# A change to a kernel

A Trainium2 kernel in raw Bass. Each change is traced through the code before it is run; then its result is given, and at the end why.

## The inputs

From the reference program:

~~~python
kernel_name = 'mk_decoder_postln_d1_seqx_r2_d1cd95'
~~~

The reference program's inputs, by name, type and shape:

~~~text
x: float32 [4, 1024, 512]
ctx_1024: float32 [4, 1024, 512]
L0_attn_wq: float32 [512, 1024]
L0_attn_wk: float32 [512, 1024]
L0_attn_wv: float32 [512, 1024]
L0_attn_wo: float32 [1024, 512]
L0_attn_rel_emb: float32 [32, 16]
L0_xattn_Wq: float32 [512, 512]
L0_xattn_bq: float32 [512]
L0_xattn_Wk: float32 [512, 512]
L0_xattn_bk: float32 [512]
L0_xattn_Wv: float32 [512, 512]
L0_xattn_bv: float32 [512]
L0_xattn_Er: float32 [1024, 32]
L0_ffn_Wg: float32 [512, 16]
L0_ffn_bg: float32 [16]
L0_ffn_w1: float32 [16, 512, 512]
L0_ffn_b1: float32 [16, 1]
L0_ffn_w2: float32 [16, 512, 512]
L0_ffn_b2: float32 [16, 1]
L0_ffn_w3: float32 [16, 512, 512]
L0_ffn_b3: float32 [16, 1]
~~~

## The kernel

This version passes the check below. Parts that the changes do not touch are left out, as marked.

~~~python
from contextlib import ExitStack
import numpy as np
import concourse.bass as bass
from concourse import mybir
F32 = mybir.dt.float32
F32R = mybir.dt.float32r
U32 = mybir.dt.uint32
ALU = mybir.AluOpType
ACT = mybir.ActivationFunctionType
AX = mybir.AxisListType
P = 128
S, D = 1024, 512
DC = D // P
ST = S // P
HALF = 512
HEADS = 16
DKV = 64
PAIRS = HEADS // 2
INNER = HEADS * DKV
IC = INNER // P
BUCKETS = 32
LINE = 2 * S
TOEP = 2 * S - P
DH = 32
QUADS = HEADS * DH // P
HPQ = P // DH
VW = DH + 2
TP = 2 * ST
QG = 2 * P
GROUPS = TP // 4
XT = HPQ * ST
LEAD = 6
XSCALE = float(DH) ** -0.5
E, TOPK = 16, 128
EPS = 1e-5
BIG = 3.0e38
EXTRA = 2
WXN = 3 * DC * P + EXTRA
def decoder_layer(nc, x, xT, cT, wqkv, wo, rel, onehot, wx, bv, erT, wg, bg, w1, b1, w2, b2, w3, b3,
                  row_base, ident_in, out):
    B = x.shape[0]
    ROWS = B * E
    with ExitStack() as ctx:
        def dram(name, shape):
            return nc.dram_tensor(name, shape, F32, kind="Internal").ap()
# ... lines 46 to 51 left out
        def sem(name):
            return ctx.enter_context(nc.semaphore(name))
        psum = ctx.enter_context(nc.psum_tensor("psum", [P, 8, HALF], F32))
        SLOT = [psum[:, 0:2, :].rearrange("p a n -> p (a n)"), psum[:, 2:4, :].rearrange("p a n -> p (a n)")]
        PT = [psum[:, 4, :], psum[:, 5, :]]
        OB = [psum[:, 6, :], psum[:, 7, :]]
# ... lines 58 to 68 left out
        table_loaded = [sem("table_a_loaded"), sem("table_b_loaded")]
        xt_free = sem("xt_free")
        w_free = sem("w_free")
        wx_free = sem("wx_free")
        wo_free = sem("wo_free")
        ct_free = sem("ct_free")
        table_free = [sem("table_a_free"), sem("table_b_free")]
        proj_for_act = sem("proj_for_act")
        proj_for_dve = sem("proj_for_dve")
        v_copied = sem("v_copied")
        scores_ready = sem("scores_ready")
        rel_ready = sem("rel_ready")
        pt_for_act = sem("pt_for_act")
        pt_for_dve = sem("pt_for_dve")
        o_ready = sem("o_ready")
# ... lines 84 to 88 left out
        k_split = sem("k_split")
        q_stacked = [sem(f"q_stacked{i}") for i in range(HPQ)]
        k_stacked = [sem(f"k_stacked{i}") for i in range(HPQ)]
        q_ready = sem("q_ready")
        k_ready = sem("k_ready")
        probs_scaled = sem("probs_scaled")
        evac_by_act = sem("evac_by_act")
        evac_by_dve = sem("evac_by_dve")
        y_added = sem("y_added")
        probs_ready = sem("probs_ready")
        pt_by_act = sem("pt_by_act")
        pt_by_dve = sem("pt_by_dve")
        o_free = sem("o_free")
        norm_ready = sem("norm_ready")
        logits_copied = sem("logits_copied")
        max_ready = sem("max_ready")
        sums_inverted = sem("sums_inverted")
# ... lines 106 to 111 left out
        skew_free = sem("skew_free")
# ... lines 113 to 117 left out
        def sbp(name, shape, dt=F32):
            return ctx.enter_context(nc.sbuf_tensor(name, shape, dt))
# ... lines 120 to 133 left out
        def sb(name, shape, dt=F32):
            return attn.enter_context(nc.sbuf_tensor(name, shape, dt))
# ... lines 136 to 144 left out
        table = [sb("table_a", [P, TOEP]), sb("table_b", [P, TOEP])]
        stack = sb("stack", [P, 2 * HPQ, S], F32R)
        vt = sb("vt", [P, ST, P])
        vx = sb("vx", [P, ST, HPQ, VW])
        sc = [sb(f"sc{i}", [P, S]) for i in range(4)]
        nmax = sb("nmax", [P, 4])
# ... lines 151 to 154 left out
        psums = sb("psums", [P, 4])
        pinv = sb("pinv", [P, 4])
        big = sb("big", [P, IC, S])
# ... lines 158 to 166 left out
        HEAD = (slice(0, DKV), slice(DKV, P))
# ... lines 168 to 170 left out
        block = attn.enter_context(nc.Block())
        def width(t):
            return P * (t + 1)
        def wide_before(i):
            return (ST - 4) * (i // ST) + max(0, i % ST - 4)
        def probs_t(j):
            h, t = j % 2, j // 2
            return pts[:, 2 * (t // 2 % 2) + h, :, P * (t % 2):P * (t % 2) + P]
        OX, REL = OB[0][:, 0:VW], OB[1]
        CONSTS = [(ident[:, :], ident_in), (wg_sb[:, :, :], wg.rearrange("(c p) e -> p c e", p=P)),
# ... lines 181 to 187 left out
        NCONST = 16 * len(CONSTS)
        @block.sync
        def _(sp):
# ... lines 191 to 199 left out
            with sp.Fori(0, B) as b:
# ... lines 201 to 209 left out
                with sp.Fori(0, PAIRS) as hp:
# ... lines 211 to 216 left out
                    for i in range(2):
                        sp.wait_ge(table_free[i], 1)
                        sp.sem_inc(table_free[i], -1)
                        base = rows_d[bass.ds(2 * hp + i, 1), :, :].rearrange("a p n -> a (p n)")
                        skewed = base[:, P - 1:P - 1 + P * (LINE - 1)].rearrange("a (p n) -> (a p) n", n=LINE - 1)
                        sp.dma_start(table[i][:, :], skewed[:, 0:TOEP]).then_inc(table_loaded[i], 16)
                sp.wait_ge(ct_free, 1)
                sp.sem_inc(ct_free, -1)
                sp.dma_start(ct, cT[bass.ds(b, 1), :, :].rearrange("a p n -> (a p) n")
                             .rearrange("p (c n) -> p c n", c=DC)).then_inc(ct_loaded, 16)
                with sp.Fori(0, QUADS) as qd:
# ... lines 228 to 231 left out
                    def stack_part(parts, at, h, r, stacked):
                        sp.dma_start(stack[DH * r:DH * r + DH, at + h, :].bitcast(F32),
                                     parts[r][DH * h:DH * h + DH, :].bitcast(F32)).then_inc(stacked[h], 16)
# ... lines 235 to 244 left out
                    LAG = 2
                    for i in range(XT + LAG):
# ... lines 247 to 255 left out
                        if j >= 0:
                            w = width(j % ST)
                            sp.wait_ge(rel_stored[j % 4], 16 * (j // 4 + 1))
                            sp.sem_inc(rel_buf_free, 1)
                            sp.wait_ge(skew_free, j + 1)
                            skewed = skew_d[j, P - 1:P - 1 + P * (w - 1)].rearrange("(p n) -> p n", n=w - 1)
                            src = bass.AP(tensor=skewed.tensor, offset=skewed.offset, ap=[[w - 1, P], [1, w]])
# ... lines 263 to 279 left out
        def _(pool):
            pool.memset(vx[:, :, :, DH:VW], 1.0).then_inc(ones_set, 1)
            with pool.Fori(0, B) as b:
                with pool.Fori(0, PAIRS):
                    for k in range(TP):
                        pool.wait_ge(sums_inverted, k + 1)
                        pool.tensor_scalar(sc[k % 4][:, :], sc[k % 4][:, :], pinv[:, k % 4:k % 4 + 1], 1.0,
                                           ALU.mult, ALU.mult).then_inc(probs_scaled, 1)
                    pool.sem_inc(sums_inverted, -TP)
                with pool.Fori(0, QUADS) as qd:
                    for i in range(XT):
                        t = i % ST
                        pool.wait_ge(skew_loaded[i % 4], 16 * (i // 4 + 1))
                        last = skw[i % 4][:, P * t:P * t + P]
                        pool.affine_select(out=last, in_=last, compare_op=ALU.is_ge, fill=-BIG, base=0,
                                           pattern=[[-1, P]], channel_multiplier=1).then_inc(masked, 1)
                    for i in range(4):
                        pool.sem_inc(skew_loaded[i], -16 * (XT // 4))
        @block.scalar
        def _(act):
            def exp_tile(k, buf, n, skewed=False, sums=None):
                act.wait_ge(max_ready, k + 1)
                if skewed:
                    act.sem_inc(skew_free, 1)
                act.activation(sc[buf][:, 0:n], sc[buf][:, 0:n], ACT.Exp, bias=nmax[:, buf:buf + 1],
                               scale=-1.0, accum_out=sums).then_inc(probs_ready, 1)
            def root_of_variance():
                act.wait_ge(var_ready, 1)
                act.sem_inc(var_ready, -1)
                act.activation(root[:, :], veps[:, :], ACT.Sqrt).then_inc(root_ready, 1)
            def even_transposes():
                for t in range(0, ST, 2):
                    act.wait_ge(pt_for_act, t // 2 + 1)
                    act.copy(xt[:, :, P * t:P * t + P], PT[0].rearrange("p (c n) -> p c n", c=DC)
                             ).then_inc(pt_by_act, 1)
                act.sem_inc(pt_for_act, -(ST // 2))
            act.wait_ge(line_made, 1)
            act.copy(line_sb, psum[0:HEADS, 0:4, :]).then_inc(line_copied, 1)
            act.wait_ge(line_stored, 16)
            for h in range(HEADS):
                act.dma_start(rows_d[h], lines_d[h:h + 1, :].to_broadcast([P, LINE])).then_inc(line_stored, 16)
            act.sem_inc(rel_buf_free, 4)
            act.wait_ge(const_loaded, NCONST)
            with act.Fori(0, B):
                with act.Fori(0, PAIRS) as hp:
                    act.wait_ge(proj_for_act, 1)
                    act.copy(qf[:, :], SLOT[0]).then_inc(q_ready, 1)
                    act.wait_ge(proj_for_act, 2)
                    act.copy(vt[:, 0:4, :], PT[0].rearrange("p (t d) -> p t d", t=4)).then_inc(v_copied, 1)
                    act.sem_inc(proj_for_act, -2)
                    def copy_turned(t, h):
                        j = 2 * t + h
                        act.wait_ge(pt_for_act, j + 1)
                        act.copy(probs_t(j)[:, 0:4, :], PT[0].rearrange("p (c n) -> p c n", c=4)
                                 ).then_inc(pt_by_act, 1)
                    def store_o(g):
                        act.wait_ge(o_ready, g + 1)
                        act.copy(big[:, bass.ds(hp, 1), QG * g:QG * g + QG].rearrange("p a n -> p (a n)"),
                                 OB[g % 2][:, 0:QG]).then_inc(o_free, 1)
                    for s in range(ST + 1):
                        if s >= 1:
                            copy_turned(s - 1, 0)
                        if s < ST:
                            for h in range(2):
                                k = 2 * s + h
                                exp_tile(k, k % 4, S, sums=psums[:, k % 4:k % 4 + 1])
                                if s == ST - 1:
                                    act.sem_inc(table_free[h], 1)
                        if s >= 1:
                            copy_turned(s - 1, 1)
                        if s >= 4 and s % 2 == 0:
                            store_o((s - 4) // 2)
                    store_o(GROUPS - 1)
                    act.sem_inc(max_ready, -TP)
                    act.sem_inc(pt_for_act, -TP)
                    act.sem_inc(o_ready, -GROUPS)
                root_of_variance()
                even_transposes()
                with act.Fori(0, QUADS):
                    for n, hi in enumerate((q_hi, k_hi)):
                        act.wait_ge(proj_for_act, n + 1)
                        act.activation(hi, SLOT[n], ACT.Identity, bias=wx_sb[:, WXN - 2 + n:WXN - 1 + n]
                                       ).then_inc(hi_ready, 1)
                    act.sem_inc(proj_for_act, -2)
                    def copy_rel(i, n):
                        m = min(HALF, width(i % ST) - n)
                        if i >= XT or m <= 0:
                            return
                        act.wait_ge(rel_ready, i + wide_before(i) + n // HALF + 1)
                        if n == 0:
                            act.wait_ge(rel_buf_free, i + 1)
                        act.copy(relb[i % 4][:, n:n + m], REL[:, 0:m]).then_inc(evac_by_act, 1)
                    for i in range(LEAD):
                        copy_rel(i, 0)
                        copy_rel(i, HALF)
                    for i in range(XT + 2):
                        copy_rel(i + LEAD, 0)
                        if 1 <= i < XT + 1:
                            exp_tile(i - 1, (i - 1) % 3, width((i - 1) % ST), skewed=True)
                        copy_rel(i + LEAD, HALF)
                        j = i - 2
                        if j >= 0 and j % ST >= 4:
                            w = width(j % ST)
                            act.wait_ge(pt_for_act, wide_before(j) + 1)
                            act.copy(ptx[j % 2][:, HALF:w], PT[1][:, 0:w - HALF]).then_inc(pt_by_act, 1)
                    act.sem_inc(max_ready, -XT)
                    act.sem_inc(pt_for_act, -wide_before(XT))
# ... lines 387 to 391 left out
        def _(dve):
            def done(ins):
                ins.then_inc(dve_self, 1)
                dve.wait_ge(dve_self, 1)
                dve.sem_inc(dve_self, -1)
            def normalize_rows():
                for t in range(ST):
                    ins = dve.bn_aggr(mv[:, t, :], stats[:, t, :])
                done(ins)
                dve.tensor_scalar(veps[:, :], mv[:, :, 1], EPS, None, ALU.add).then_inc(var_ready, 1)
                dve.wait_ge(root_ready, 1)
                dve.sem_inc(root_ready, -1)
# ... lines 404 to 411 left out
            def odd_transposes():
                for t in range(1, ST, 2):
                    dve.wait_ge(pt_for_dve, t // 2 + 1)
                    dve.tensor_copy(xt[:, :, P * t:P * t + P], PT[1].rearrange("p (c n) -> p c n", c=DC)
                                    ).then_inc(pt_by_dve, 1)
                dve.sem_inc(pt_for_dve, -(ST // 2))
            dve.wait_ge(ones_set, 1)
            dve.wait_ge(const_loaded, NCONST)
            done(dve.tensor_copy(er_stack[:, :], er_raw[:, :]))
            dve.tensor_tensor(er_stack[DKV:P, :], er_raw[DKV:P, :], er_stack[DKV:P, :].bitcast(F32), ALU.subtract
                              ).then_inc(er_ready, 1)
            with dve.Fori(0, B):
                with dve.Fori(0, PAIRS):
                    dve.wait_ge(proj_for_dve, 1)
                    dve.tensor_copy(kf[:, :], SLOT[1]).then_inc(k_ready, 1)
                    dve.wait_ge(proj_for_dve, 2)
                    dve.tensor_copy(vt[:, 4:8, :], PT[1].rearrange("p (t d) -> p t d", t=4)).then_inc(v_copied, 1)
                    dve.sem_inc(proj_for_dve, -2)
                    def add_bias(t, h):
                        k = 2 * t + h
                        if t == 0:
                            dve.wait_ge(table_loaded[h], 16)
                            dve.sem_inc(table_loaded[h], -16)
                        dve.wait_ge(scores_ready, k + 1)
                        off = P * (ST - 1 - t)
                        dve.tensor_tensor_reduce(sc[k % 4][:, :], SLOT[h], table[h][:, off:off + S], -1.0,
                                                 BIG, ALU.add, ALU.min, nmax[:, k % 4:k % 4 + 1]
                                                 ).then_inc(max_ready, 1)
                    def invert_sum(t, h):
                        k = 2 * t + h
                        dve.wait_ge(probs_ready, k + 1)
                        dve.reciprocal(pinv[:, k % 4:k % 4 + 1], psums[:, k % 4:k % 4 + 1]
                                       ).then_inc(sums_inverted, 1)
                    def copy_turned(t, h):
                        j = 2 * t + h
                        dve.wait_ge(pt_for_dve, j + 1)
                        dve.tensor_copy(probs_t(j)[:, 4:8, :], PT[1].rearrange("p (c n) -> p c n", c=4)
                                        ).then_inc(pt_by_dve, 1)
                    for s in range(ST + 1):
                        if s < ST:
                            add_bias(s, 0)
                        if s >= 1:
                            copy_turned(s - 1, 0)
                        if s < ST:
                            add_bias(s, 1)
                            invert_sum(s, 0)
                        if s >= 1:
                            copy_turned(s - 1, 1)
                        if s < ST:
                            invert_sum(s, 1)
                    dve.sem_inc(scores_ready, -TP)
                    dve.sem_inc(probs_ready, -TP)
                    dve.sem_inc(pt_for_dve, -TP)
                dve.wait_ge(xr_loaded, 16)
                dve.sem_inc(xr_loaded, -16)
                for t in range(ST):
                    dve.wait_ge(y_ready, t + 1)
# ... lines 469 to 475 left out
                with dve.Fori(0, QUADS) as qd:
# ... lines 477 to 483 left out
                    for n in range(2):
                        dve.wait_ge(proj_for_dve, 1 + n)
                        for t in range(4):
                            ins = dve.tensor_tensor(
# ... lines 488 to 492 left out
                    for i in range(XT + 4):
                        if i < XT:
                            w = width(i % ST)
                            dve.wait_ge(scores_ready, i + 1)
                            dve.wait_ge(masked, i + 1)
                            dve.tensor_tensor_reduce(sc[i % 3][:, 0:w], SLOT[i % 2][:, 0:w], skw[i % 4][:, 0:w],
                                                     -XSCALE, BIG, ALU.add, ALU.min, nmax[:, i % 3:i % 3 + 1]
                                                     ).then_inc(max_ready, 1)
                        if i >= 4:
                            j = i - 4
                            h, t = j // ST, j % ST
                            dve.wait_ge(o_ready, j + 1)
                            done(dve.reciprocal(rx[:, j % 2:j % 2 + 1], OX[:, DH:DH + 1]))
                            cols = xr[:, t, bass.ds(qd * P + DH * h, DH)]
                            dve.scalar_tensor_tensor(out=cols, in0=OX[:, 0:DH], scalar=rx[:, j % 2:j % 2 + 1],
                                                     in1=cols, op0=ALU.mult, op1=ALU.add).then_inc(o_free, 1)
                        if 2 <= i < XT + 2:
                            j = i - 2
                            w = min(HALF, width(j % ST))
                            dve.wait_ge(pt_for_dve, j + 1)
                            dve.tensor_copy(ptx[j % 2][:, 0:w], PT[0][:, 0:w]).then_inc(pt_by_dve, 1)
                    done(dve.drain())
                    dve.sem_inc(scores_ready, -XT)
# ... lines 516 to 534 left out
        def _(pe):
            def transpose_rows():
                for t in range(ST):
                    pe.wait_ge(norm_ready, t + 1)
                    if t >= 2:
                        pe.wait_ge(pt_by_dve if t % 2 else pt_by_act, t // 2)
                    for c in range(DC):
                        mm = pe.transpose(PT[t % 2][:, P * c:P * c + P], xr[:, t, P * c:P * c + P], ident[:, :])
                    mm.then_inc(pt_for_dve if t % 2 else pt_for_act, 1)
                pe.wait_ge(pt_by_act, ST // 2)
                pe.wait_ge(pt_by_dve, ST // 2)
                pe.sem_inc(pt_by_act, -(ST // 2))
                pe.sem_inc(pt_by_dve, -(ST // 2))
# ... lines 548 to 555 left out
            with pe.Fori(0, B):
                pe.wait_ge(xt_loaded, 16)
                pe.sem_inc(xt_loaded, -16)
                def project_qk(a):
                    if a == 0:
                        pe.wait_ge(w_loaded, 16)
                        pe.sem_inc(w_loaded, -16)
                    for n in range(2):
                        for c in range(DC):
                            mm = pe.matmul(psum[:, 2 * a + n, :], w_sb[:, a, c, :],
                                           xt[:, c, HALF * n:HALF * n + HALF], start=(c == 0), stop=(c == DC - 1))
                    mm.then_inc((proj_for_act, proj_for_dve)[a], 1)
                def project_v(n):
                    for t in range(4):
                        tok = P * (4 * n + t)
                        for c in range(DC):
                            mm = pe.matmul(PT[n][:, P * t:P * t + P], xt[:, c, tok:tok + P],
                                           w_sb[:, 2, c, :], start=(c == 0), stop=(c == DC - 1))
                    mm.then_inc((proj_for_act, proj_for_dve)[n], 1)
                def score(t):
                    if t == 0:
                        pe.wait_ge(q_ready, 1)
                        pe.sem_inc(q_ready, -1)
                        pe.wait_ge(k_ready, 1)
                        pe.sem_inc(k_ready, -1)
                    else:
                        pe.wait_ge(max_ready, 2 * t)
                    for n in range(2):
                        for h in range(2):
                            mm = pe.matmul(psum[:, 2 * h + n, :], qf[HEAD[h], P * t:P * t + P],
                                           kf[HEAD[h], HALF * n:HALF * n + HALF], start=True, stop=True)
                            if n == 1:
                                mm.then_inc(scores_ready, 1)
                def turn(t, h):
                    j = 2 * t + h
                    if j == 0:
                        pe.wait_ge(v_copied, 2)
                        pe.sem_inc(v_copied, -2)
                        pe.sem_inc(w_free, 1)
                    pe.wait_ge(probs_scaled, j + 1)
                    for half in range(2):
                        if j >= 1:
                            pe.wait_ge((pt_by_act, pt_by_dve)[half], j)
                        for c in range(4):
                            col = P * (4 * half + c)
                            mm = pe.transpose(PT[half][:, P * c:P * c + P], sc[j % 4][:, col:col + P], ident[:, :])
                        mm.then_inc((pt_for_act, pt_for_dve)[half], 1)
                def weigh(g, half):
                    pe.wait_ge((pt_by_act, pt_by_dve)[half], 4 * g + 4)
                    if half == 0:
                        pe.wait_ge(o_free, g + 1)
                    for c in range(4 * half, 4 * half + 4):
                        for h in range(2):
                            mm = pe.matmul(OB[g % 2][HEAD[h], 0:QG], vt[:, c, HEAD[h]],
                                           pts[:, 2 * (g % 2) + h, c, :], start=(c == 0), stop=(c == ST - 1))
                    if half == 1:
                        mm.then_inc(o_ready, 1)
                def attend(more):
                    project_v(0)
                    project_v(1)
                    for s in range(ST + 1):
                        if s < ST:
                            score(s)
                        if s >= 1:
                            turn(s - 1, 0)
                        if s >= 3:
                            weigh((s - 3) // 2, (s - 3) % 2)
                        if s == ST and more:
                            pe.wait_ge(max_ready, TP)
                            project_qk(0)
                        if s >= 1:
                            turn(s - 1, 1)
                    if more:
                        project_qk(1)
                    weigh(GROUPS - 1, 0)
                    weigh(GROUPS - 1, 1)
                    pe.sem_inc(probs_scaled, -TP)
                    pe.sem_inc(pt_by_act, -TP)
                    pe.sem_inc(pt_by_dve, -TP)
                    pe.sem_inc(o_free, -GROUPS)
# ... lines 636 to 639 left out
                attend(False)
                pe.wait_ge(o_free, 2)
                pe.wait_ge(wo_loaded, 16)
                pe.sem_inc(wo_loaded, -16)
# ... lines 644 to 656 left out
                with pe.Fori(0, QUADS):
                    def project(a, src):
                        for n in range(2):
                            for c in range(DC):
                                mm = pe.matmul(psum[:, 2 * a + n, :], wxw[:, a, c, :],
                                               src[:, c, HALF * n:HALF * n + HALF], start=(c == 0), stop=(c == DC - 1))
                        return mm
                    def relative(i, n):
# ... lines 665 to 676 left out
                        pe.matmul(REL[:, 0:m], stack[:, h, P * t:P * t + P], er_stack[:, S - w + n:S - w + n + m],
                                  start=True, stop=True).then_inc(rel_ready, 1)
                    pe.wait_ge(wx_loaded, 16)
                    pe.sem_inc(wx_loaded, -16)
                    project(0, xt).then_inc(proj_for_act, 1)
                    project(1, ct).then_inc(proj_for_act, 1)
                    for n in range(2):
                        for t in range(4):
                            tok = P * (4 * n + t)
                            for c in range(DC):
                                mm = pe.matmul(PT[n][:, P * t:P * t + P], ct[:, c, tok:tok + P],
                                               wxw[:, 2, c, :], start=(c == 0), stop=(c == DC - 1))
                        mm.then_inc(proj_for_dve, 1)
                    for i in range(LEAD):
                        relative(i, 0)
                        relative(i, HALF)
                    for i in range(XT + 4):
# ... lines 694 to 697 left out
                        if i < XT:
# ... lines 699 to 705 left out
                            if 2 <= i < 4:
                                pe.wait_ge(probs_ready, i - 1)
                            if t == 0:
                                pe.wait_ge(k_stacked[h], 64)
                                pe.sem_inc(k_stacked[h], -64)
                            for n in range(0, w, HALF):
                                m = min(HALF, w - n)
                                mm = pe.matmul(SLOT[i % 2][:, n:n + m], stack[:, h, P * t:P * t + P],
                                               stack[:, HPQ + h, n:n + m], start=True, stop=True)
                            mm.then_inc(scores_ready, 1)
                        relative(i + LEAD, 0)
                        if i >= 4:
# ... lines 718 to 761 left out
        def sf(name, shape, dt=F32):
            return ffn.enter_context(nc.sbuf_tensor(name, shape, dt))
# ... lines 764 to 786 left out
        BANK = [psum[:, i, :] for i in range(8)]
# ... lines 788 to 810 left out
        def store_rows(sp, b):
            sp.wait_ge(fin_ready, b + 1)
            sp.dma_start(out[b].rearrange("(t p) d -> p t d", p=P), fin[b % 2][:, :, :]
                         ).then_inc(fin_stored[b % 2], 16)
        @block2.sync
        def _(sp):
            sp.dma_start(pr[:, :], logit_d.rearrange("b e n -> (b e) n")).then_inc(lg_loaded, 16)
            for n in range(2):
                sp.sem_inc(we_free[n], 1)
            with sp.Fori(0, E) as e:
                for n, w in enumerate((w1, w2, w3)):
                    sp.wait_ge(we_free[n], 1)
                    sp.sem_inc(we_free[n], -1)
                    sp.dma_start(w_e[n][:, :, :], w[bass.ds(e, 1), :, :].rearrange("a (c p) n -> p (a c) n", p=P)
                                 ).then_inc(we_loaded[n], 16)
            sp.wait_ge(experts_done, 1)
            for b in range(B):
                if b >= 2:
                    sp.wait_ge(fin_stored[b % 2], 16 * (b // 2))
                sp.dma_start(fin[b % 2][:, :, :], y_d[b * S:b * S + S, :].rearrange("(t p) d -> p t d", p=P)
                             ).then_inc(fin_loaded[b % 2], 16)
                if b >= 1:
                    store_rows(sp, b - 1)
            store_rows(sp, B - 1)
            for i in range(min(2, B)):
                sp.wait_ge(fin_stored[i], 16 * ((B + 1 - i) // 2))
        @block2.gpsimd
        def _(pool):
            def gather(e):
                pool.tensor_copy(idx_g[:, :], rows[:, :, bass.ds(e, 1)].rearrange("p b a -> p (b a)")
                                 ).then_inc(idx_copied, 1)
                pool.wait_ge(idx_copied, 1)
                pool.sem_inc(idx_copied, -1)
                for b in range(B):
                    pool.indirect_dma_start(tok[:, b, :], None, x2_d,
                                            bass.IndirectOffsetOnAxis(ap=idx_g[:, b:b + 1], axis=0)
                                            ).then_inc(gathered[b], 16)
            pool.wait_ge(picks_done, 1)
            gather(0)
            pool.sem_inc(oute_free, 1)
            with pool.Fori(0, E) as e:
                pool.wait_ge(tok_free, 1)
                pool.sem_inc(tok_free, -1)
                pool.tensor_copy(idx_s[:, :], idx_g[:, :]).then_inc(idx_copied, 1)
                pool.wait_ge(idx_copied, 1)
                pool.sem_inc(idx_copied, -1)
                gather(e + 1)
                pool.wait_ge(oute_ready, 1)
                pool.sem_inc(oute_ready, -1)
                for b in range(B):
                    pool.indirect_dma_start(y_d, bass.IndirectOffsetOnAxis(ap=idx_s[:, b:b + 1], axis=0),
                                            oute[:, b, :], None, compute_op=ALU.add).then_inc(scattered[b], 16)
                for b in range(B):
                    pool.wait_ge(scattered[b], 16 * (e + 1))
                pool.sem_inc(oute_free, 1)
            for b in range(B):
                pool.wait_ge(gathered[b], 16 * (E + 1))
            pool.sem_inc(experts_done, 1)
        @block2.scalar
        def _(act):
            act.wait_ge(row_max_ready, 1)
            act.activation(pr[:, :], pr[:, :], ACT.Exp, bias=rmax[:, :], accum_out=rsum[:, :]
                           ).then_inc(row_exp_ready, 1)
            for b in range(B):
                act.wait_ge(fin_var, b + 1)
                act.activation(froot[:, b % 2, :], fve[:, b % 2, :], ACT.Sqrt).then_inc(fin_root, 1)
        @block2.vector
        def _(dve):
            def done(ins):
                ins.then_inc(dve_self, 1)
                dve.wait_ge(dve_self, 1)
                dve.sem_inc(dve_self, -1)
# ... lines 883 to 903 left out
            NT = B * P
# ... lines 905 to 946 left out
        def _(pe):
            pe.wait_ge(picked, 1)
            pe.transpose(BANK[0][:, 0:ROWS], row_no[:, :], ident[0:ROWS, 0:ROWS])
            pe.transpose(BANK[1][:, 0:ROWS], top[:, :], ident[0:ROWS, 0:ROWS]).then_inc(picks_turned, 1)
            NT = B * P
            with pe.Fori(0, E) as e:
                for b in range(B):
                    pe.wait_ge(gathered[b], 16 * (e + 1))
                for c in range(DC):
                    pe.wait_ge(bank_empty, c + 1)
                    for b in range(B):
                        mm = pe.transpose(BANK[c][:, P * b:P * b + P], tok[:, b, P * c:P * c + P], ident[:, :])
                    mm.then_inc(bank_full, 1)
                for layer in range(2):
                    src = (tokT, hid[0])[layer]
                    for o in range(DC):
                        pe.wait_ge(bank_empty, DC * (layer + 1) + o + 1)
                        if o == 0:
                            pe.wait_ge(bank_empty, 8 + DC * (layer + 1))
                            pe.wait_ge(we_loaded[layer], 16)
                            pe.sem_inc(we_loaded[layer], -16)
                            pe.sem_inc((tok_free, we_free[0])[layer], 1)
                        for c in range(DC):
                            mm = pe.matmul(BANK[4 * (1 - layer) + o][:, 0:NT], w_e[layer][:, c, P * o:P * o + P],
                                           src[:, c, :], start=(c == 0), stop=(c == DC - 1))
                        mm.then_inc(bank_full, 1)
                    if layer == 0:
                        pe.sem_inc(we_free[2], 1)
                pe.wait_ge(bank_empty, 8 + 3 * DC)
                pe.sem_inc(we_free[1], 1)
                pe.wait_ge(we_loaded[2], 16)
                pe.sem_inc(we_loaded[2], -16)
                for b in range(B):
                    for c in range(DC):
                        mm = pe.matmul(BANK[4 + b], hid[1][:, c, P * b:P * b + P], w_e[2][:, c, :],
                                       start=(c == 0), stop=(c == DC - 1))
                    mm.then_inc(bank_full, 1)
                pe.sem_inc(bank_empty, -(3 * DC + B))
        ffn.close()
_BUCKETS, _FAR = 32, 128
def _bucket_of_distance():
    rel = np.arange(-(S - 1), S + 1)
    n, half = np.abs(rel), _BUCKETS // 2
    exact = half // 2
    far = exact + (np.log(np.maximum(n, 1).astype(np.float32) / np.float32(exact))
                   / np.float32(np.log(_FAR / exact)) * np.float32(half - exact)).astype(np.int32)
    bucket = (rel > 0) * half + np.where(n < exact, n, np.minimum(far, half - 1))
    return (np.arange(_BUCKETS)[:, None] == bucket[None, :]).astype(np.float32)
def kernel(**inputs):
# ... lines 996 to 999 left out
    def columns(t):
        return t.reshape(nb, S, DC, P).transpose(0, 3, 2, 1).reshape(nb, P, DC * S)
    def chunks(w, groups):
        return w.reshape(DC, P, groups, P).transpose(2, 1, 0, 3)
# ... lines 1004 to 1015 left out
    for name, v in arrays.items():
        v = np.ascontiguousarray(v)
        feeds[f"{name}_dram"] = v
        aps[name] = nc.dram_tensor(f"{name}_dram", v.shape, mybir.dt.from_np(v.dtype), kind="ExternalInput").ap()
    out = nc.dram_tensor("out_dram", (nb, S, D), F32, kind="ExternalOutput").ap()
# ... lines 1021 to 1024 left out
~~~

## The check

Each version is built for the chip and then run in the instruction-level simulator with its race detector on. The run must end, and the outputs must be finite and agree with the reference within bounds. A version can fail by a data race, a semaphore race, a deadlock, NaN or inf, wrong values, a read of memory that it has not written, or a refusal by the build. The simulator fills memory that was never written with NaN and refuses most reads of bytes that still belong to an earlier tile. The race detector takes semaphore waits and drains, with what follows from them, as order. Queue order serves between TensorE's matmuls and transposes, except in the row-tile case below; on another engine it does not order a compute instruction's write after an earlier compute instruction's read, whatever the distance. It also counts as data races, when nothing orders them, two engines on one PSUM bank and 32-partition quadrant, reads included; two matmuls from different row tiles of one tiling mode into one bank and quadrant; and two Pool instructions in which different Q7 cores both read or both write the same 16 partitions, the cores being counted from each operand's start partition. A wait on an engine's compute instruction covers its earlier compute instructions. Most reads of SBUF or PSUM bytes last written under another tensor's name are refused, padding included.

## Change 1, to the kernel above

~~~diff
--- before.py
+++ after.py
@@ -73,9 +73,14 @@
         wo_free = sem("wo_free")
         ct_free = sem("ct_free")
         table_free = [sem("table_a_free"), sem("table_b_free")]
+        q_projected = sem("q_projected")
+        k_projected = sem("k_projected")
+        v_for_act = sem("v_for_act")
+        v_for_dve = sem("v_for_dve")
         proj_for_act = sem("proj_for_act")
         proj_for_dve = sem("proj_for_dve")
-        v_copied = sem("v_copied")
+        v_by_act = sem("v_by_act")
+        v_by_dve = sem("v_by_dve")
         scores_ready = sem("scores_ready")
         rel_ready = sem("rel_ready")
         pt_for_act = sem("pt_for_act")
@@ -89,6 +94,7 @@
         k_split = sem("k_split")
         q_stacked = [sem(f"q_stacked{i}") for i in range(HPQ)]
         k_stacked = [sem(f"k_stacked{i}") for i in range(HPQ)]
+        slot_read = sem("slot_read")
         q_ready = sem("q_ready")
         k_ready = sem("k_ready")
         probs_scaled = sem("probs_scaled")
@@ -297,10 +303,9 @@
                         pool.sem_inc(skew_loaded[i], -16 * (XT // 4))
         @block.scalar
         def _(act):
-            def exp_tile(k, buf, n, skewed=False, sums=None):
+            def exp_tile(k, buf, n, release, sums=None):
                 act.wait_ge(max_ready, k + 1)
-                if skewed:
-                    act.sem_inc(skew_free, 1)
+                act.sem_inc(release, 1)
                 act.activation(sc[buf][:, 0:n], sc[buf][:, 0:n], ACT.Exp, bias=nmax[:, buf:buf + 1],
                                scale=-1.0, accum_out=sums).then_inc(probs_ready, 1)
             def root_of_variance():
@@ -321,38 +326,51 @@
             act.sem_inc(rel_buf_free, 4)
             act.wait_ge(const_loaded, NCONST)
             with act.Fori(0, B):
-                with act.Fori(0, PAIRS) as hp:
-                    act.wait_ge(proj_for_act, 1)
+                def copy_q():
+                    act.wait_ge(q_projected, 1)
+                    act.sem_inc(q_projected, -1)
                     act.copy(qf[:, :], SLOT[0]).then_inc(q_ready, 1)
-                    act.wait_ge(proj_for_act, 2)
-                    act.copy(vt[:, 0:4, :], PT[0].rearrange("p (t d) -> p t d", t=4)).then_inc(v_copied, 1)
-                    act.sem_inc(proj_for_act, -2)
-                    def copy_turned(t, h):
-                        j = 2 * t + h
-                        act.wait_ge(pt_for_act, j + 1)
-                        act.copy(probs_t(j)[:, 0:4, :], PT[0].rearrange("p (c n) -> p c n", c=4)
-                                 ).then_inc(pt_by_act, 1)
-                    def store_o(g):
-                        act.wait_ge(o_ready, g + 1)
-                        act.copy(big[:, bass.ds(hp, 1), QG * g:QG * g + QG].rearrange("p a n -> p (a n)"),
-                                 OB[g % 2][:, 0:QG]).then_inc(o_free, 1)
-                    for s in range(ST + 1):
-                        if s >= 1:
-                            copy_turned(s - 1, 0)
-                        if s < ST:
-                            for h in range(2):
-                                k = 2 * s + h
-                                exp_tile(k, k % 4, S, sums=psums[:, k % 4:k % 4 + 1])
-                                if s == ST - 1:
-                                    act.sem_inc(table_free[h], 1)
-                        if s >= 1:
-                            copy_turned(s - 1, 1)
-                        if s >= 4 and s % 2 == 0:
-                            store_o((s - 4) // 2)
-                    store_o(GROUPS - 1)
+                def copy_turned(t, h):
+                    j = 2 * t + h
+                    act.wait_ge(pt_for_act, j + 1)
+                    act.copy(probs_t(j)[:, 0:4, :], PT[0].rearrange("p (c n) -> p c n", c=4)).then_inc(pt_by_act, 1)
+                def store_o(hp, g):
+                    act.wait_ge(o_ready, g + 1)
+                    act.copy(big[:, bass.ds(hp, 1), QG * g:QG * g + QG].rearrange("p a n -> p (a n)"),
+                             OB[g % 2][:, 0:QG]).then_inc(o_free, 1)
+                def exponentials(t):
+                    for h in range(2):
+                        k = 2 * t + h
+                        exp_tile(k, k % 4, S, release=slot_read, sums=psums[:, k % 4:k % 4 + 1])
+                        if t == ST - 1:
+                            act.sem_inc(table_free[h], 1)
+                def soften(hp, more):
+                    exponentials(0)
+                    act.wait_ge(v_for_act, 1)
+                    act.sem_inc(v_for_act, -1)
+                    act.copy(vt[:, 0:4, :], PT[0].rearrange("p (t d) -> p t d", t=4)).then_inc(v_by_act, 1)
+                    exponentials(1)
+                    copy_turned(0, 0)
+                    copy_turned(0, 1)
+                    for t in range(2, ST):
+                        copy_turned(t - 1, 0)
+                        exponentials(t)
+                        copy_turned(t - 1, 1)
+                        if t >= 4 and t % 2 == 0:
+                            store_o(hp, (t - 4) // 2)
+                    store_o(hp, GROUPS - 2)
+                    if more:
+                        copy_q()
+                    copy_turned(ST - 1, 0)
+                    copy_turned(ST - 1, 1)
+                    store_o(hp, GROUPS - 1)
                     act.sem_inc(max_ready, -TP)
                     act.sem_inc(pt_for_act, -TP)
                     act.sem_inc(o_ready, -GROUPS)
+                copy_q()
+                with act.Fori(0, PAIRS - 1) as pair:
+                    soften(pair, True)
+                soften(PAIRS - 1, False)
                 root_of_variance()
                 even_transposes()
                 with act.Fori(0, QUADS):
@@ -375,7 +393,7 @@
                     for i in range(XT + 2):
                         copy_rel(i + LEAD, 0)
                         if 1 <= i < XT + 1:
-                            exp_tile(i - 1, (i - 1) % 3, width((i - 1) % ST), skewed=True)
+                            exp_tile(i - 1, (i - 1) % 3, width((i - 1) % ST), release=skew_free)
                         copy_rel(i + LEAD, HALF)
                         j = i - 2
                         if j >= 0 and j % ST >= 4:
@@ -421,47 +439,62 @@
             dve.tensor_tensor(er_stack[DKV:P, :], er_raw[DKV:P, :], er_stack[DKV:P, :].bitcast(F32), ALU.subtract
                               ).then_inc(er_ready, 1)
             with dve.Fori(0, B):
-                with dve.Fori(0, PAIRS):
-                    dve.wait_ge(proj_for_dve, 1)
+                def copy_k():
+                    dve.wait_ge(k_projected, 1)
+                    dve.sem_inc(k_projected, -1)
                     dve.tensor_copy(kf[:, :], SLOT[1]).then_inc(k_ready, 1)
-                    dve.wait_ge(proj_for_dve, 2)
-                    dve.tensor_copy(vt[:, 4:8, :], PT[1].rearrange("p (t d) -> p t d", t=4)).then_inc(v_copied, 1)
-                    dve.sem_inc(proj_for_dve, -2)
-                    def add_bias(t, h):
-                        k = 2 * t + h
-                        if t == 0:
-                            dve.wait_ge(table_loaded[h], 16)
-                            dve.sem_inc(table_loaded[h], -16)
-                        dve.wait_ge(scores_ready, k + 1)
-                        off = P * (ST - 1 - t)
-                        dve.tensor_tensor_reduce(sc[k % 4][:, :], SLOT[h], table[h][:, off:off + S], -1.0,
-                                                 BIG, ALU.add, ALU.min, nmax[:, k % 4:k % 4 + 1]
-                                                 ).then_inc(max_ready, 1)
-                    def invert_sum(t, h):
-                        k = 2 * t + h
-                        dve.wait_ge(probs_ready, k + 1)
-                        dve.reciprocal(pinv[:, k % 4:k % 4 + 1], psums[:, k % 4:k % 4 + 1]
-                                       ).then_inc(sums_inverted, 1)
-                    def copy_turned(t, h):
-                        j = 2 * t + h
-                        dve.wait_ge(pt_for_dve, j + 1)
-                        dve.tensor_copy(probs_t(j)[:, 4:8, :], PT[1].rearrange("p (c n) -> p c n", c=4)
-                                        ).then_inc(pt_by_dve, 1)
-                    for s in range(ST + 1):
-                        if s < ST:
-                            add_bias(s, 0)
-                        if s >= 1:
-                            copy_turned(s - 1, 0)
-                        if s < ST:
-                            add_bias(s, 1)
-                            invert_sum(s, 0)
-                        if s >= 1:
-                            copy_turned(s - 1, 1)
-                        if s < ST:
-                            invert_sum(s, 1)
+                def add_bias(t, h):
+                    k = 2 * t + h
+                    if t == 0:
+                        dve.wait_ge(table_loaded[h], 16)
+                        dve.sem_inc(table_loaded[h], -16)
+                    dve.wait_ge(scores_ready, k + 1)
+                    off = P * (ST - 1 - t)
+                    dve.tensor_tensor_reduce(sc[k % 4][:, :], SLOT[h], table[h][:, off:off + S], -1.0,
+                                             BIG, ALU.add, ALU.min, nmax[:, k % 4:k % 4 + 1]
+                                             ).then_inc(max_ready, 1)
+                def invert_sum(t, h):
+                    k = 2 * t + h
+                    dve.wait_ge(probs_ready, k + 1)
+                    dve.reciprocal(pinv[:, k % 4:k % 4 + 1], psums[:, k % 4:k % 4 + 1]
+                                   ).then_inc(sums_inverted, 1)
+                def copy_turned(t, h):
+                    j = 2 * t + h
+                    dve.wait_ge(pt_for_dve, j + 1)
+                    dve.tensor_copy(probs_t(j)[:, 4:8, :], PT[1].rearrange("p (c n) -> p c n", c=4)
+                                    ).then_inc(pt_by_dve, 1)
+                def add_biases(more):
+                    add_bias(0, 0)
+                    add_bias(0, 1)
+                    invert_sum(0, 0)
+                    invert_sum(0, 1)
+                    add_bias(1, 0)
+                    add_bias(1, 1)
+                    invert_sum(1, 0)
+                    dve.wait_ge(v_for_dve, 1)
+                    dve.sem_inc(v_for_dve, -1)
+                    dve.tensor_copy(vt[:, 4:8, :], PT[1].rearrange("p (t d) -> p t d", t=4)).then_inc(v_by_dve, 1)
+                    copy_turned(0, 0)
+                    invert_sum(1, 1)
+                    copy_turned(0, 1)
+                    for t in range(2, ST):
+                        add_bias(t, 0)
+                        copy_turned(t - 1, 0)
+                        add_bias(t, 1)
+                        invert_sum(t, 0)
+                        copy_turned(t - 1, 1)
+                        invert_sum(t, 1)
+                    copy_turned(ST - 1, 0)
+                    if more:
+                        copy_k()
+                    copy_turned(ST - 1, 1)
                     dve.sem_inc(scores_ready, -TP)
                     dve.sem_inc(probs_ready, -TP)
                     dve.sem_inc(pt_for_dve, -TP)
+                copy_k()
+                with dve.Fori(0, PAIRS - 1):
+                    add_biases(True)
+                add_biases(False)
                 dve.wait_ge(xr_loaded, 16)
                 dve.sem_inc(xr_loaded, -16)
                 for t in range(ST):
@@ -564,14 +597,14 @@
                         for c in range(DC):
                             mm = pe.matmul(psum[:, 2 * a + n, :], w_sb[:, a, c, :],
                                            xt[:, c, HALF * n:HALF * n + HALF], start=(c == 0), stop=(c == DC - 1))
-                    mm.then_inc((proj_for_act, proj_for_dve)[a], 1)
+                    mm.then_inc((q_projected, k_projected)[a], 1)
                 def project_v(n):
                     for t in range(4):
                         tok = P * (4 * n + t)
                         for c in range(DC):
                             mm = pe.matmul(PT[n][:, P * t:P * t + P], xt[:, c, tok:tok + P],
                                            w_sb[:, 2, c, :], start=(c == 0), stop=(c == DC - 1))
-                    mm.then_inc((proj_for_act, proj_for_dve)[n], 1)
+                    mm.then_inc((v_for_act, v_for_dve)[n], 1)
                 def score(t):
                     if t == 0:
                         pe.wait_ge(q_ready, 1)
@@ -579,7 +612,7 @@
                         pe.wait_ge(k_ready, 1)
                         pe.sem_inc(k_ready, -1)
                     else:
-                        pe.wait_ge(max_ready, 2 * t)
+                        pe.wait_ge(slot_read, 2 * t)
                     for n in range(2):
                         for h in range(2):
                             mm = pe.matmul(psum[:, 2 * h + n, :], qf[HEAD[h], P * t:P * t + P],
@@ -588,13 +621,14 @@
                                 mm.then_inc(scores_ready, 1)
                 def turn(t, h):
                     j = 2 * t + h
-                    if j == 0:
-                        pe.wait_ge(v_copied, 2)
-                        pe.sem_inc(v_copied, -2)
-                        pe.sem_inc(w_free, 1)
                     pe.wait_ge(probs_scaled, j + 1)
                     for half in range(2):
-                        if j >= 1:
+                        if j == 0:
+                            pe.wait_ge((v_by_act, v_by_dve)[half], 1)
+                            pe.sem_inc((v_by_act, v_by_dve)[half], -1)
+                            if half == 1:
+                                pe.sem_inc(w_free, 1)
+                        else:
                             pe.wait_ge((pt_by_act, pt_by_dve)[half], j)
                         for c in range(4):
                             col = P * (4 * half + c)
@@ -611,22 +645,27 @@
                     if half == 1:
                         mm.then_inc(o_ready, 1)
                 def attend(more):
+                    score(0)
                     project_v(0)
+                    score(1)
                     project_v(1)
-                    for s in range(ST + 1):
-                        if s < ST:
-                            score(s)
-                        if s >= 1:
-                            turn(s - 1, 0)
-                        if s >= 3:
-                            weigh((s - 3) // 2, (s - 3) % 2)
-                        if s == ST and more:
-                            pe.wait_ge(max_ready, TP)
-                            project_qk(0)
-                        if s >= 1:
-                            turn(s - 1, 1)
+                    turn(0, 0)
+                    turn(0, 1)
+                    for t in range(2, ST):
+                        score(t)
+                        turn(t - 1, 0)
+                        if t >= 3:
+                            weigh((t - 3) // 2, (t - 3) % 2)
+                        turn(t - 1, 1)
+                    weigh(GROUPS - 2, 1)
+                    pe.wait_ge(slot_read, TP)
+                    pe.sem_inc(slot_read, -TP)
+                    if more:
+                        project_qk(0)
+                    turn(ST - 1, 0)
                     if more:
                         project_qk(1)
+                    turn(ST - 1, 1)
                     weigh(GROUPS - 1, 0)
                     weigh(GROUPS - 1, 1)
                     pe.sem_inc(probs_scaled, -TP)
~~~

### Trace

1. Hunks in order.
 - Semaphores: adds `q_projected`, `k_projected`, `v_for_act`, `v_for_dve`, `v_by_act`, `v_by_dve`, `slot_read`; drops `v_copied` (net +6).
 - `exp_tile`: always increments `release` after its wait on `max_ready`.
 - ACT pair loop: split into `copy_q`, `soften`, last pair peeled; the v copy moves after `exponentials(0)`, and `copy_q` of the next pair moves before `copy_turned(ST-1, 0)`. Touches banks 0, 1, 4, 6, 7 and `qf`, `vt`, `sc`, `psums`, `pts`, `big`, and reads `nmax`.
 - Cross `exp_tile`: passes `release=skew_free`.
 - DVE: the same split; `copy_k` before `copy_turned(ST-1, 1)`. Touches banks 0-3, 5 and `kf`, `vt`, `sc`, `nmax`, `pinv`, `pts`, and reads `psums` and `table`.
 - PE: projections signal the new names; `score` waits on `slot_read`; `turn` takes the v waits per half; `attend` is reordered.

2. Semaphore space and operands. The hardware has 256 semaphores per core, per the Trainium skill (the overview), of which some are reserved. The printed names, lists included, are below that, so +6 is small. Lines 636-639 are left out; the count of loops on ACT and DVE (1 copy, PAIRS-1 passes with `more`, 1 without) matches the printed `attend(False)` if those lines project once and loop PAIRS-1 times, which cannot be read. Whether an unseen line names `v_copied` cannot be read either. `store_o(7, g)` gives `bass.ds` a plain 7; the slice is `big[:, 7:8, ...]`, within IC = 8.

3. `slot_read`. Does it prove that DVE has read the slot? `exp_tile` runs `act.wait_ge(max_ready, k + 1)` and then increments, so value 2t means `max_ready` reached 2t, set by `tensor_tensor_reduce` on completion. `score(1)` waits 2, `score(4)` waits 8, `score(7)` waits 14, and `wait_ge(slot_read, TP)` waits 16, then subtracts 16. ACT cannot add the next pair's first count before that: it needs scores of a later `score(0)`, which follows on PE. The value never runs ahead, so no wait can be met by a wrong increment.

4. Pair start, run by hand. PE: `score(0)` after `q_ready` and `k_ready`; `project_v(0)`; `score(1)` waiting on `slot_read` 2. DVE does `add_bias(0,0)` and `(0,1)`, giving `max_ready` 2; ACT adds 2 without needing the v projection first. `score(1)` runs, then `project_v(1)`. DVE: `invert_sum(0,*)` needs `probs_ready` 1, 2, present from `exponentials(0)`; `add_bias(1,*)`; `invert_sum(1,0)` needs 3, which ACT gives after its v copy from `project_v(0)`, already issued. DVE then takes `v_for_dve`. `turn(0,0)` half 0 needs `v_by_act`, half 1 needs `v_by_dve`; DVE has already issued that copy before `copy_turned(0,0)`. `turn(0,1)` needs `pt_by_act` 1: ACT copies j=0 after `exponentials(1)`, whose `max_ready` 4 came earlier. No cycle here.

5. Middle trip, t=4. `score(4)` needs `slot_read` 8 (from `exponentials(3)`); `turn(3,0)` needs `probs_scaled` 7, following `invert_sum(3,0)` of the step before, and `pt_by_act` 6, copied in ACT's step 3. `weigh(0,1)` needs `pt_by_dve` 4, also past. ACT's `store_o(0)` waits `o_ready` 1, from that `weigh`, which waits for nothing later on ACT. At t=6 `store_o(1)` meets `weigh(1,1)` the same way.

6. Pair end. PE: t=7 ends with `weigh(2,0)` and `turn(6,1)`, then `weigh(2,1)` (needs `pt_by_dve` 12), `slot_read` 16, `project_qk(0)`, `turn(7,0)`, `project_qk(1)`, `turn(7,1)`. ACT: `store_o(2)`, `copy_q`, then `copy_turned(7,0)`. `turn(7,0)` needs `pt_by_act` 14, given before `store_o(2)`. DVE: `copy_turned(7,0)`, `copy_k`, `copy_turned(7,1)`; PE issues in that very order. `w_loaded` depends on `w_free`, added at `turn(0,0)`, long before. The queues line up.

7. Could the early `copy_q`/`copy_k` let next-pair counts mix with the resets at the tail? PE may raise `scores_ready` to 17 before DVE subtracts 16. DVE is the printed self-attention waiter; its wait for 16 precedes `copy_k`, whose `k_ready` orders PE's new increment after it, and its next wait follows its own subtraction. `max_ready` may likewise pass 16 before ACT subtracts; ACT's wait for 16 precedes `copy_q`, and PE no longer waits on that name in `score`. The old `pe.wait_ge(max_ready, 2 * t)` would have been fooled; `slot_read` replaces it. `sums_inverted` next rises only after `probs_scaled` 16 was seen by PE. `pt_for_act`, `probs_ready` and `o_ready` rise again only after ACT or DVE has left its tail, since new tiles need their new-pair work. Each closes.

8. Banks. `project_qk(0)` writes banks 0-1 after all 16 reads (step 3); `copy_q` reads them while PE writes banks 4-5 and then 2-3. `score(0)` waits for both copies before it writes banks 0-3. `project_v(0)` rewrites bank 4 after `weigh(3,0)` waited `pt_by_act` 16, and bank 5 after `pt_by_dve` 16. `turn(0,0)` takes each bank after its own v copy. Row tiles: `score` h=0 goes to banks 0-1 and h=1 to 2-3, so two row tiles never meet in a bank. Bank × quadrant collisions, which the Trainium skill (PSUM) calls an error, do not arise.

9. SBUF reuse.
 - `sc[k%4]`: `add_bias(2,0)` writes `sc[0]`, read last by `turn(0,0)`; DVE waited `pt_for_dve` 1 in `copy_turned(0,0)` first. `add_bias(2,1)` follows `copy_turned(0,1)`. `add_bias(3,*)` follows `copy_turned(1,*)` of t=2.
 - `nmax`: column 2 is rewritten at k=6 after `invert_sum(1,0)` waited `probs_ready` 3.
 - `pinv`: column 0 at k=4 follows `pt_for_dve` 1, which follows Pool's scaling.
 - `psums`: ACT's exp k+4 waits on a DVE reduce issued after the reciprocal of k, and a wait covers earlier instructions.
 - `pts`: t=4 overwrites group 0 after `turn(4,0)`, issued behind `weigh(0,1)`; t=6 likewise behind `weigh(1,1)`; PE matmuls complete in program order per the Trainium skill (TensorE).
 - `qf`, `kf`: rewritten after `q_projected`/`k_projected`, both behind `score(7)`.
 - `vt`: rewritten behind the previous `weigh(3,1)` through `v_for_act`/`v_for_dve`; read by `weigh(0,0)` after both v waits.
 - `w_sb`: `w_free` is added at `half == 1`, when both v copies are past, so all three projections have finished reading.

10. Exits. After the peeled pair `o_free` is tested at 2 just as before, with all four stores counted if it starts at 2 (its start is in unseen lines). `slot_read`, `v_*`, `q_projected` and `k_projected` all return to 0, so a second batch starts clean. `proj_for_act` and `proj_for_dve` now count only the cross part, 0 to 2.

11. Forecast. No order, count or value was found broken. The riskiest new access is the next pair's `score(0)` and the reset counters around it; `copy_q` stands after the last wait on `max_ready` and `copy_k` after the last waits on `scores_ready` and `probs_ready`, and `pe.wait_ge(slot_read, TP)` guards the slots. What remains is in unseen lines. The version should pass.

Verdict before the run: it passes the check (chance of passing: 90 in 100).

### Result

The version passed the check. It also gave the right result on a Trainium2 chip.

## Why change 1 passed

A near version failed with a semaphore race:

~~~text
SemaphoreRace: PE (I-2134) waits for semaphore $159 max_ready >= 2 but is not ordered after Activation (I-729) (decremented it to 0), which can make it false again: on hardware the wait may pass before that, after it, or never.
~~~

From that version to this one:

~~~diff
--- before.py
+++ after.py
@@ -95,4 +95,5 @@
         q_stacked = [sem(f"q_stacked{i}") for i in range(HPQ)]
         k_stacked = [sem(f"k_stacked{i}") for i in range(HPQ)]
+        slot_read = sem("slot_read")
         q_ready = sem("q_ready")
         k_ready = sem("k_ready")
@@ -303,8 +304,7 @@
         @block.scalar
         def _(act):
-            def exp_tile(k, buf, n, skewed=False, sums=None):
+            def exp_tile(k, buf, n, release, sums=None):
                 act.wait_ge(max_ready, k + 1)
-                if skewed:
-                    act.sem_inc(skew_free, 1)
+                act.sem_inc(release, 1)
                 act.activation(sc[buf][:, 0:n], sc[buf][:, 0:n], ACT.Exp, bias=nmax[:, buf:buf + 1],
                                scale=-1.0, accum_out=sums).then_inc(probs_ready, 1)
@@ -342,5 +342,5 @@
                     for h in range(2):
                         k = 2 * t + h
-                        exp_tile(k, k % 4, S, sums=psums[:, k % 4:k % 4 + 1])
+                        exp_tile(k, k % 4, S, release=slot_read, sums=psums[:, k % 4:k % 4 + 1])
                         if t == ST - 1:
                             act.sem_inc(table_free[h], 1)
@@ -394,5 +394,5 @@
                         copy_rel(i + LEAD, 0)
                         if 1 <= i < XT + 1:
-                            exp_tile(i - 1, (i - 1) % 3, width((i - 1) % ST), skewed=True)
+                            exp_tile(i - 1, (i - 1) % 3, width((i - 1) % ST), release=skew_free)
                         copy_rel(i + LEAD, HALF)
                         j = i - 2
@@ -613,5 +613,5 @@
                         pe.sem_inc(k_ready, -1)
                     else:
-                        pe.wait_ge(max_ready, 2 * t)
+                        pe.wait_ge(slot_read, 2 * t)
                     for n in range(2):
                         for h in range(2):
@@ -659,6 +659,7 @@
                         turn(t - 1, 1)
                     weigh(GROUPS - 2, 1)
+                    pe.wait_ge(slot_read, TP)
+                    pe.sem_inc(slot_read, -TP)
                     if more:
-                        pe.wait_ge(max_ready, TP)
                         project_qk(0)
                     turn(ST - 1, 0)
~~~

The easiest place to break is PE's slot wait at the start of the next pair. `copy_q()` now stands before `act.sem_inc(max_ready, -TP)`, so `q_ready` no longer shows that ACT has done its reset. PE can then reach the next pair's `score(1)` while `max_ready` still holds the old 16.

In the near version `score` still had `pe.wait_ge(max_ready, 2 * t)`. For t = 1 that is the message's `max_ready >= 2`, "not ordered after" the ACT decrement to 0, likely the tail's `act.sem_inc(max_ready, -TP)`. A wait met by the stale count could let PE overwrite banks that DVE is still reading (not run on a chip).

The rule comes from the message: a wait must be ordered before or after a decrement that can make it false again. Here `pe.wait_ge(slot_read, 2 * t)` replaces that wait. ACT raises `slot_read` only after `act.wait_ge(max_ready, k + 1)`, so the count still proves DVE's read. PE itself waits for 16 and then runs `pe.sem_inc(slot_read, -TP)`, before the next `score(0)` that ACT's next increment depends on. `max_ready` is now waited on only by ACT in the printed lines, and ACT resets it.

In the kernel before the change, the ACT reset preceded the next pair's `act.copy(qf[:, :], SLOT[0]).then_inc(q_ready, 1)`, for which `score(0)` waits; that ordered the old wait.

The trace in hindsight. The forecast was right. Step 7 decided it, with step 3: it saw that `max_ready` "may likewise pass 16 before ACT subtracts", that the old PE wait "would have been fooled", and that `slot_read` replaces it. The near version's message confirms this. One detail in step 8 is wrong: `project_v(0)` writes only bank 4, and it is `project_v(1)`, issued later, that rewrites bank 5; the order the step claims still holds. Step 2 left the pair count and any unseen use of `v_copied` open, and step 10 assumed that `o_free` starts at 2, in left-out lines. The pass settles that those lines build and run with the change, but it does not show their text.

To carry over. When a copy that releases another engine is moved ahead of a semaphore reset, check every other engine's wait on that semaphore for an order after the reset. A count that the waiting engine itself resets, before the work that leads to the next increment, keeps that order.
